# Broadcast of the per-group router scale: loads per group and half into double-buffered slots, with partition-split multiplies

A Trainium2 kernel in raw Bass, reviewed for correctness before it was run.

## The reference

~~~python
import numpy as np
import jax
import jax.numpy as jnp
def _softmax(x, axis=-1):
    return jax.nn.softmax(x, axis=axis)
def _gelu(x):
    return jax.nn.gelu(x, approximate=True)
def _silu(x):
    return jax.nn.silu(x)
def _sigmoid(x):
    return jax.nn.sigmoid(x)
def _layernorm(x, axis=-1, eps=1e-05):
    m = jnp.mean(x, axis=axis, keepdims=True)
    v = jnp.var(x, axis=axis, keepdims=True)
    return (x - m) / jnp.sqrt(v + eps)
def _scatter_add(tgt, idx, src, axis=0):
    return tgt.at[idx].add(src)
def _segment_sum(src, seg, n):
    return jax.ops.segment_sum(src, seg, n)
kernel_name = 'mk_macaron_d1_jaxref_r4_e3b5d6'
def setup_inputs(seed: int=0):
    np.random.seed(seed)
    _w = jnp.asarray
    def _L0_attn_setup():
        import jax, jax.numpy as jnp
        import numpy as np
        DIM = 512
        H = 4
        KD = 512
        VD = 256
        DK = KD // H
        DV = VD // H
        LOW = 16
        NORMALIZER = 16.0
        EPS = 1e-05
        CHUNK = 64
        B, L = (2, 1024)
        def _chunk_gla(q, k, v, gk):
            b_, h_, l_, dk = q.shape
            dv = v.shape[-1]
            nc = l_ // CHUNK
            scale = dk ** (-0.5)
            def to_chunks(t):
                d = t.shape[-1]
                return t.reshape(b_, h_, nc, CHUNK, d).transpose(2, 0, 1, 3, 4)
            qc, kc, vc, gc = map(to_chunks, (q, k, v, gk))
            mask = jnp.tril(jnp.ones((CHUNK, CHUNK), bool))
            def step(S, inp):
                qi, ki, vi, gi = inp
                b = jnp.cumsum(gi, axis=-2)
                qe = qi * jnp.exp(b) * scale
                kd = ki * jnp.exp(-b)
                A = jnp.einsum('bhcd,bhsd->bhcs', qe, kd)
                A = jnp.where(mask, A, 0.0)
                o = jnp.einsum('bhcs,bhsv->bhcv', A, vi) + jnp.einsum('bhcd,bhdv->bhcv', qe, S)
                blast = b[..., -1:, :]
                S_new = jnp.exp(blast)[..., 0, :, None] * S + jnp.einsum('bhcd,bhcv->bhdv', ki * jnp.exp(blast - b), vi)
                return (S_new, o)
            S0 = jnp.zeros((b_, h_, dk, dv), q.dtype)
            _, outs = jax.lax.scan(step, S0, (qc, kc, vc, gc))
            return outs.transpose(1, 2, 0, 3, 4).reshape(b_, h_, l_, dv)
        key = jax.random.key(seed)
        ks = jax.random.split(key, 10)
        s = 0.02
        return {'x': jax.random.normal(ks[0], (B, L, DIM), jnp.float32), 'Wq': jax.random.normal(ks[1], (DIM, KD), jnp.float32) * s, 'Wk': jax.random.normal(ks[2], (DIM, KD), jnp.float32) * s, 'Wv': jax.random.normal(ks[3], (DIM, VD), jnp.float32) * s, 'Wgk1': jax.random.normal(ks[4], (DIM, LOW), jnp.float32) * s, 'Wgk2': jax.random.normal(ks[5], (LOW, KD), jnp.float32) * s, 'bgk2': jnp.zeros((KD,), jnp.float32), 'Wg': jax.random.normal(ks[6], (DIM, VD), jnp.float32) * s, 'Wnorm': jnp.ones((DV,), jnp.float32), 'Wo': jax.random.normal(ks[7], (VD, DIM), jnp.float32) * s}
    _L0_attn_in = _L0_attn_setup()
    def _L0_ffn_setup():
        import jax, jax.numpy as jnp
        import numpy as np
        TOP_K = 8
        NEG_INF = -1000000000.0
        key = jax.random.key(seed)
        ks = jax.random.split(key, 6)
        B, S, H, I, E, G, GS = (1, 512, 512, 352, 64, 8, 8)
        sc = 0.02
        return {'hidden_states': jax.random.normal(ks[0], (B, S, H), jnp.float32), 'gate_w': jax.random.normal(ks[1], (E, H), jnp.float32) * sc, 'mask_up_w': jax.random.normal(ks[2], (G, H, GS), jnp.float32) * sc, 'gate_proj_w': jax.random.normal(ks[3], (G, I, H), jnp.float32) * sc, 'up_proj_w': jax.random.normal(ks[4], (G, I, H), jnp.float32) * sc, 'down_proj_w': jax.random.normal(ks[5], (G, H, I), jnp.float32) * sc, 'inv_map': jnp.arange(G * GS, dtype=jnp.int64).reshape(G, GS)}
    _L0_ffn_in = _L0_ffn_setup()
    _d = {'L0_attn_x': _L0_attn_in['x'], 'L0_attn_Wq': _L0_attn_in['Wq'], 'L0_attn_Wk': _L0_attn_in['Wk'], 'L0_attn_Wv': _L0_attn_in['Wv'], 'L0_attn_Wgk1': _L0_attn_in['Wgk1'], 'L0_attn_Wgk2': _L0_attn_in['Wgk2'], 'L0_attn_bgk2': _L0_attn_in['bgk2'], 'L0_attn_Wg': _L0_attn_in['Wg'], 'L0_attn_Wnorm': _L0_attn_in['Wnorm'], 'L0_attn_Wo': _L0_attn_in['Wo'], 'L0_ffn_gate_w': _L0_ffn_in['gate_w'], 'L0_ffn_mask_up_w': _L0_ffn_in['mask_up_w'], 'L0_ffn_gate_proj_w': _L0_ffn_in['gate_proj_w'], 'L0_ffn_up_proj_w': _L0_ffn_in['up_proj_w'], 'L0_ffn_down_proj_w': _L0_ffn_in['down_proj_w'], 'L0_ffn_inv_map': _L0_ffn_in['inv_map']}
    _x0 = _d['L0_attn_x']
    _d['L0_attn_x'] = jax.random.normal(jax.random.fold_in(jax.random.key(seed), 1), (2, 1024, 512), dtype=_x0.dtype)
    del _x0
    return _d
def reference(L0_attn_x, L0_attn_Wq, L0_attn_Wk, L0_attn_Wv, L0_attn_Wgk1, L0_attn_Wgk2, L0_attn_bgk2, L0_attn_Wg, L0_attn_Wnorm, L0_attn_Wo, L0_ffn_gate_w, L0_ffn_mask_up_w, L0_ffn_gate_proj_w, L0_ffn_up_proj_w, L0_ffn_down_proj_w, L0_ffn_inv_map):
    def _L0_attn_ref(x, Wq, Wk, Wv, Wgk1, Wgk2, bgk2, Wg, Wnorm, Wo):
        import jax, jax.numpy as jnp
        import numpy as np
        DIM = 512
        H = 4
        KD = 512
        VD = 256
        DK = KD // H
        DV = VD // H
        LOW = 16
        NORMALIZER = 16.0
        EPS = 1e-05
        CHUNK = 64
        B, L = (2, 1024)
        def _chunk_gla(q, k, v, gk):
            b_, h_, l_, dk = q.shape
            dv = v.shape[-1]
            nc = l_ // CHUNK
            scale = dk ** (-0.5)
            def to_chunks(t):
                d = t.shape[-1]
                return t.reshape(b_, h_, nc, CHUNK, d).transpose(2, 0, 1, 3, 4)
            qc, kc, vc, gc = map(to_chunks, (q, k, v, gk))
            mask = jnp.tril(jnp.ones((CHUNK, CHUNK), bool))
            def step(S, inp):
                qi, ki, vi, gi = inp
                b = jnp.cumsum(gi, axis=-2)
                qe = qi * jnp.exp(b) * scale
                kd = ki * jnp.exp(-b)
                A = jnp.einsum('bhcd,bhsd->bhcs', qe, kd)
                A = jnp.where(mask, A, 0.0)
                o = jnp.einsum('bhcs,bhsv->bhcv', A, vi) + jnp.einsum('bhcd,bhdv->bhcv', qe, S)
                blast = b[..., -1:, :]
                S_new = jnp.exp(blast)[..., 0, :, None] * S + jnp.einsum('bhcd,bhcv->bhdv', ki * jnp.exp(blast - b), vi)
                return (S_new, o)
            S0 = jnp.zeros((b_, h_, dk, dv), q.dtype)
            _, outs = jax.lax.scan(step, S0, (qc, kc, vc, gc))
            return outs.transpose(1, 2, 0, 3, 4).reshape(b_, h_, l_, dv)
        b_, l_, _ = x.shape
        def heads(t, d):
            return t.reshape(b_, l_, H, d).transpose(0, 2, 1, 3)
        q = heads(x @ Wq, DK)
        k = heads(x @ Wk, DK)
        v = heads(x @ Wv, DV)
        gk = heads(x @ Wgk1 @ Wgk2 + bgk2, DK)
        gk = jax.nn.log_sigmoid(gk) / NORMALIZER
        o = _chunk_gla(q, k, v, gk)
        o = o.transpose(0, 2, 1, 3)
        g = (x @ Wg).reshape(b_, l_, H, DV)
        rms = o * jax.lax.rsqrt(jnp.mean(o * o, axis=-1, keepdims=True) + EPS) * Wnorm
        o = rms * (g * jax.nn.sigmoid(g))
        return o.reshape(b_, l_, VD) @ Wo
    def _L0_ffn_ref(hidden_states, gate_w, mask_up_w, gate_proj_w, up_proj_w, down_proj_w, inv_map):
        import jax, jax.numpy as jnp
        import numpy as np
        TOP_K = 8
        NEG_INF = -1000000000.0
        B, S, H = hidden_states.shape
        x = hidden_states.reshape(-1, H)
        N = x.shape[0]
        E = gate_w.shape[0]
        scores = jax.nn.softmax(x @ gate_w.T, axis=-1)
        topk_w, topk_idx = jax.lax.top_k(scores, TOP_K)
        w_e = jnp.zeros((N, E), x.dtype).at[jnp.arange(N)[:, None], topk_idx].add(topk_w)
        flat = w_e[:, inv_map]
        scalar = flat.sum(-1)
        soft = jax.nn.softmax(jnp.where(flat == 0, NEG_INF, flat), axis=-1)
        xg = x[:, None, :] + jnp.einsum('ngi,ghi->ngh', soft, mask_up_w)
        g = jnp.einsum('ngh,gih->ngi', xg, gate_proj_w)
        u = jnp.einsum('ngh,gih->ngi', xg, up_proj_w)
        a = jax.nn.silu(g) * u
        d = jnp.einsum('ngi,ghi->ngh', a, down_proj_w)
        y = jnp.einsum('ng,ngh->nh', scalar, d)
        return y.reshape(B, S, H)
    x = L0_attn_x
    x = x + 0.5 * _L0_ffn_ref(_layernorm(x, axis=-1), L0_ffn_gate_w, L0_ffn_mask_up_w, L0_ffn_gate_proj_w, L0_ffn_up_proj_w, L0_ffn_down_proj_w, L0_ffn_inv_map)
    x = x + _L0_attn_ref(_layernorm(x, axis=-1), L0_attn_Wq, L0_attn_Wk, L0_attn_Wv, L0_attn_Wgk1, L0_attn_Wgk2, L0_attn_bgk2, L0_attn_Wg, L0_attn_Wnorm, L0_attn_Wo)
    x = x + 0.5 * _L0_ffn_ref(_layernorm(x, axis=-1), L0_ffn_gate_w, L0_ffn_mask_up_w, L0_ffn_gate_proj_w, L0_ffn_up_proj_w, L0_ffn_down_proj_w, L0_ffn_inv_map)
    return x
_drawn_inputs = setup_inputs
def setup_inputs(seed=0):
    import zlib
    import numpy as np
    out = dict(_drawn_inputs(seed))
    spreads = {'L0_attn_bgk2': (0.0, 0.8), 'L0_attn_Wnorm': (1.0, 0.6)}
    factors = {'L0_attn_Wgk1': 8.0,
     'L0_attn_Wgk2': 8.0,
     'L0_ffn_gate_w': 8.0,
     'L0_ffn_mask_up_w': 8.0,
     'L0_ffn_gate_proj_w': 6.664,
     'L0_ffn_up_proj_w': 6.701,
     'L0_ffn_down_proj_w': 6.565}
    for name, (base, spread) in spreads.items():
        noise = np.random.default_rng([zlib.crc32(name.encode()), seed]).standard_normal(out[name].shape)
        drawn = base * np.exp(spread * noise) if base else spread * noise
        out[name] = jnp.asarray(drawn.astype(out[name].dtype))
    for name, factor in factors.items():
        out[name] = (out[name] * factor).astype(out[name].dtype)
    return out
~~~

## The kernel before

This version passed the check below.

Parts that the change does not touch are left out, as marked.

~~~python
from contextlib import ExitStack
import numpy as np
import concourse.bass as bass
from concourse import mybir
ALU = mybir.AluOpType
ACT = mybir.ActivationFunctionType
AX = mybir.AxisListType
F32 = mybir.dt.float32
F32R = mybir.dt.float32r
I32 = mybir.dt.int32
P = 128
TOK = 2048
D = 512
KC = D // P
NB = 512
BLOCKS = TOK // NB
NT = NB // P
E = 64
HE = E // 2
G = 8
GS = E // G
I = 352
HALF = G * I // 2 // P
CH = 2 * HALF
TOPK = 8
H = 4
DV = 64
LOW = 16
CK = 64
NCK = NB // CK
Q = 32
NQ = P // Q
EPS = 1e-5
SCALE = float(P) ** -0.5
NORM = 1.0 / 16.0
GW = 2 * P * KC
W_LO, W_M, WW = GW, 2 * GW, 2 * GW + 2 * P
SLABS = 7
S_VG, S_QK, S_WO = 0, 2, 6
PHASES = 8
BLK = (0, 1, 2, 0, 3, 1, 2, 3)
FINAL = (False, False, False, True, False, True, True, True)
ATT = {1: 0, 2: 1, 4: 2, 5: 3}
LN_R = (0, 1, 3, 5, 6, 8, 10, 11)
LN_T = (2, 4, 7, 9)
SLOTS = 3 * CH
def phase_a(b):
    return BLK.index(b)
def att_phase(t):
    return (1, 2, 4, 5)[t]
def build(nc, x, wgu, wdn, wat, w_gate, w_mup, w_gk1, w_gk2, bgk, wnorm, inv, c_id, c_mask, c_reset, c_iota, c_rank, out):
    with ExitStack() as ctx:
        def sb(name, shape, dt=F32):
            return ctx.enter_context(nc.sbuf_tensor(name, shape, dt))
        def sem(name):
            return ctx.enter_context(nc.semaphore(name))
        scr_w = nc.dram_tensor("scr_w", (CH, P, WW), F32, kind="Internal").ap()
        scr_d = nc.dram_tensor("scr_d", (CH, P, 2 * D), F32, kind="Internal").ap()
        scr_s = nc.dram_tensor("scr_s", (2, G, NB), F32, kind="Internal").ap()
        wt = sb("wt", [P, 2, WW], F32R)
        dt = sb("dt", [P, 2, 2 * D], F32R)
        tw = sb("tw", [P, 2, 2 * GW], F32R)
        x_res = sb("x_res", [P, 3, NT, D])
        x_hi = sb("x_hi", [P, 2, NQ, KC, NT, Q], F32R)
        x_lo = sb("x_lo", [P, 2, NQ, KC, NT, Q], F32R)
        softT = sb("softT", [P, 2, 2, NB], F32R)
        s_bc = sb("s_bc", [P, 4, NB])
        a_hi = sb("a_hi", [P, 2, NT, NQ, Q], F32R)
        a_lo = sb("a_lo", [P, 2, NT, NQ, Q], F32R)
        scal = sb("scal", [P, NT, G])
        scal_sq = sb("scal_sq", [P, NT * G])
        sig = sb("sig", [P, NB])
        act_t = sb("act_t", [P, NB])
        gate_s = sb("gate_s", [P, KC, 2 * E], F32R)
        k1_s = sb("k1_s", [P, KC, P], F32R)
        gk2_s = sb("gk2_s", [P, D], F32R)
        zs = sb("zs", [P, NB], F32R)
        og = sb("og", [P, 2, 2, 2, P], F32R)
        bias = sb("bias", [P, H])
        wn = sb("wn", [P, DV])
        ident = sb("ident", [P, P])
        fold_m = sb("fold_m", [P, 2 * E])
        reset = sb("reset", [P, NB])
        perm_i = sb("perm_i", [P, E], I32)
        perm_w = sb("perm_w", [P, E])
        rank = sb("rank", [P, 2, E])
        iota = sb("iota", [P, 1])
        cut = sb("cut", [P, NT])
        stats = sb("stats", [P, NT, 6])
        mv = sb("mv", [P, NT, 2])
        ve = sb("ve", [P, NT])
        rstd = sb("rstd", [P, NT])
        shift = sb("shift", [P, NT])
        mhalf = sb("mhalf", [P, NT])
        r_m = sb("r_m", [P, NT * G])
        r_s = sb("r_s", [P, NT * G])
        top = sb("top", [P, NT, TOPK])
        tb = sb("tb", [P, 6, NB])
        b_all = sb("b_all", [P, H, NB])
        q_all = sb("q_all", [P, H, NB])
        k_all = sb("k_all", [P, H, NB])
        k2t = sb("k2t", [P, NT, P])
        scm = sb("scm", [P, 2, NT, P])
# ... lines 104 to 129 left out
        route = tb_flat[:, 5 * NT * E:5 * NT * E + NT * 2 * P].rearrange("p (t c) -> p t c", t=NT)
        lgT = tb_flat[:, 5 * NT * E + NT * 2 * P:5 * NT * E + NT * 2 * P + NB].rearrange(
            "p (i b t) -> p i b t", i=NT, b=NQ)
        gated_sq = tb_flat[:, 0:2 * NB].rearrange("p (j v b t) -> p j v b t", j=NQ, v=2, b=NQ)
        soft_hi, soft_lo = (route[:, 2 * i:2 * i + 2, 0:P].rearrange("p h (i t) -> p h i t", i=NT) for i in range(2))
        e_pos, e_neg, e_rest = tb[:, 0:2, :], tb[:, 2:4, :], tb[:, 4:6, :]
# ... lines 136 to 138 left out
        bank = [ctx.enter_context(nc.psum_tensor(f"bank{i}", [P, NB], F32)) for i in range(8)]
        YB, GB, UB, W0, W1 = bank[0:4], bank[4], bank[5], bank[6], bank[7]
        def g_bank(n):
            return YB[2 * n - 2] if n in (1, 2) else GB
        def u_bank(n):
            return YB[2 * n - 1] if n in (1, 2) else UB
        def first_w(c):
            return (wt, tw)[c % 4 // 2][:, c % 2, 0:2 * GW]
# ... lines 147 to 164 left out
        m_mm, m_raw_ok, m_top_ok, m_ok = (sem(n) for n in ("m_mm", "m_raw_ok", "m_top_ok", "m_ok"))
        s_in, st_s = [sem(f"s_in{i}") for i in range(2)], sem("st_s")
        pool_init, setup_hi, setup_lo = (sem(n) for n in ("pool_init", "setup_hi", "setup_lo"))
        zero_ok = sem("zero_ok")
        g_ok, u_ok, d_used, sig_ok, t1_ok, t2_ok, a_hi_ok, a_lo_ok, x_ok = (
            sem(n) for n in ("g_ok", "u_ok", "d_used", "sig_ok", "t1_ok", "t2_ok", "a_hi_ok", "a_lo_ok", "x_ok"))
        stats_ok, mv_ok, ve_ok, rstd_ok, xn_ok, xT_ok, sq_ok, x_hi_ok, x_lo_ok = (
            sem(n) for n in ("stats_ok", "mv_ok", "ve_ok", "rstd_ok", "xn_ok", "xT_ok", "sq_ok", "x_hi_ok", "x_lo_ok"))
# ... lines 173 to 190 left out
        x_t = x.rearrange("(b t p) d -> b p t d", p=P, t=NT)
        out_t = out.rearrange("(b t p) d -> b p t d", p=P, t=NT)
        N_CONST = 5
        def wait(eng, s, v):
            if v > 0:
                eng.wait_ge(s, v)
        def cols(i, n=P):
            return slice(i * n, (i + 1) * n)
        def xr(b):
            return x_res[:, b % 3, :, :]
        def turned(s):
            return x_lo[:, s, :, :, :, :].bitcast(F32)
        def by_quarter(a):
            return a.rearrange("p i b t -> p b i t")
        def in_order(a):
            return a.rearrange("p (b i t) -> p b i t", b=NQ, i=NT)
        def stat_slot(p):
            return 27 if p - 1 in ATT else 21
        def norm_slot(p):
            return 31 if p - 1 in ATT else 24
        def split_slot(p):
            return 36 if p - 1 in ATT else 33
        def routing_slot(p, k):
            return k if p == 0 or p - 1 not in ATT or k < 38 else (None if k == 38 else k - 1)
        def router_src(p):
            return q_all[:] if p == phase_a(3) else xr(BLK[p])
        def chunk(n):
            p, i = n // CH, n % CH
            return CH - 1 - i if p % 2 else i
        def group_rows(c):
            j, half = c // 2, c % 2
            ends = [r for r in range(32, P, 32) if (j * P + r) % I == 0]
            return [(half * (G // 2) + (j * P + r0) // I, r0, r1) for r0, r1 in zip([0] + ends, ends + [P])]
        def s_fill(n):
            return 16 * sum(len(group_rows(chunk(i))) for i in range(n % 2, n + 1, 2))
        def step_of(k):
            return {31: 5, 32: 1, 33: 2}.get(k, (k - 30) % 6)
        SPLIT = {4: S_VG, 9: S_VG + 1, 18: S_QK, 20: S_QK + 1, 24: S_QK + 2, 26: S_QK + 3, 28: S_WO}
        block = ctx.enter_context(nc.Block())
        @block.sync
        def _(sp):
            def raw_gate_up(c):
                j, half = c // 2, c % 2
                wait(sp, gu_lo_ok, c - 1)
                sp.dma_start(raw_gu[:, half, :], wgu[half, j]).then_inc(raw_gu_in[half], 16)
            def raw_down(c):
                j, half = c // 2, c % 2
                wait(sp, d_lo_ok, c - 1)
                sp.dma_start(raw_d[:, half, :], wdn[half, j]).then_inc(raw_d_in[half], 16)
            def load_w(p, i):
                n = p * CH + i
                c = chunk(n)
                half = c % 2
                if p == 1 and i < 6:
                    sp.wait_ge(st_w[c % 4], 16 * len(range(c % 4, CH, 4)))
                if p == 1 and i < 4:
                    sp.wait_ge(st_m[half], 16 * HALF)
                sp.wait_ge(u_ok, n - 1)
                sp.dma_start(wt[:, half, :].bitcast(F32), scr_w[c]).then_inc(w_in[half], 16)
            def load_d(p, i):
                n = p * CH + i
                c = chunk(n)
                half = c % 2
                if p == 1 and i < 4:
                    sp.wait_ge(st_d[half], 16 * HALF)
                sp.wait_ge(d_used, n - 1)
                sp.dma_start(dt[:, half, :].bitcast(F32), scr_d[c]).then_inc(d_in[half], 16)
            def move_soft(p, first):
# ... lines 259 to 283 left out
            for c in range(2, CH):
# ... lines 285 to 291 left out
                if c in (4, 7):
                    b = (4, 7).index(c) + 1
                    sp.dma_start(xr(b), x_t[b]).then_inc(ld_x[b], 16)
            for p in range(1, PHASES):
                for c in range(CH):
                    if c == 4 and p in ATT:
# ... lines 298 to 300 left out
                    if c > 2:
                        load_d(p, c - 1)
                    if c == (12 if p in ATT else 10) and p + 1 < PHASES:
                        move_squares(LN_R[p + 1], (p + 1) % 2)
                    if c == 17 and p + 1 < PHASES:
                        move_soft(p + 1, 0)
                    if p == 3 and c == 2:
# ... lines 308 to 316 left out
            for i in range(NT):
                sp.wait_ge(x_ok, PHASES * NT - NT + i + 1)
                sp.dma_start(out_t[3][:, i, :], xr(3)[:, i, :]).then_inc(st_last, 16)
            for i in range(NT):
# ... lines 321 to 323 left out
        def _(pool):
# ... lines 325 to 342 left out
            def first_scales():
                for i, n in ((0, 1), (1, 1), (2, 2)):
# ... lines 345 to 350 left out
                    for j in range(i, i + n):
                        nc.gpsimd.tensor_scalar(shift[:, j:j + 1], mv[:, j, 0:1], rstd[:, j:j + 1], -1.0, ALU.mult, ALU.mult).then_inc(shift_ok, 1)
            def store_w(c):
                pool.wait_ge(gu_lo_ok, c + 1)
# ... lines 355 to 366 left out
            def first_slab(t):
                if t == 0:
                    pool.wait_ge(decay_ok, 1)
                else:
                    pool.wait_ge(o_ok, t * H)
                load_t(t, S_VG)
            def attention(t, q):
# ... lines 374 to 379 left out
                nc.gpsimd.tensor_tensor(
                    gt[:].rearrange("p t (h v) -> p (t h) v", h=H), gt[:].rearrange("p t (h v) -> p (t h) v", h=H),
                    wn[:].unsqueeze(1).broadcast_to([P, NT * H, DV]), ALU.mult).then_inc(gtw_ok, 1)
                for n in range(S_QK + 2, SLABS):
                    load_t(t, n)
# ... lines 385 to 426 left out
            for q in range(1, PHASES):
# ... lines 428 to 431 left out
                if q in ATT:
                    attention(ATT[q], q)
                if q + 1 < PHASES:
                    rstd_of(LN_R[q + 1])
                if q in ATT:
                    attention_tail(ATT[q], q)
                elif q + 1 < PHASES:
                    move_soft(q + 1, 2)
        @block.scalar
        def _(act):
# ... lines 442 to 455 left out
            def t_hi(t, s):
# ... lines 457 to 462 left out
                elif t == 0:
                    act.wait_ge(u_ok, CH)
                    act.wait_ge(st_w[2 + s], 16 * len(range(2 + s, CH, 4)))
                else:
                    act.wait_ge(wo_ok, t * NT)
                copy(tw[:, n % 2, 0:GW], raw_t).then_inc(t_hi_ok, 1)
# ... lines 469 to 487 left out
            def router(p, k):
# ... lines 489 to 503 left out
                elif k == 46:
                    act.wait_ge(scalT_ok, p + 1)
                    act.dma_start(scr_s[p % 2].rearrange("g (b i t) -> b i g t", b=NQ, i=NT), scal_sq[:]).then_inc(st_s, 16)
                elif k in (49, 50) and p == 0:
                    i = k - 49
# ... lines 509 to 519 left out
            def attention(t, k, q):
# ... lines 521 to 547 left out
                elif 22 <= k <= 29:
                    h = (k - 22) // 2
                    if k % 2 == 0:
                        act.wait_ge(q_mm, t * H + h + 1)
                        wait(act, o_ok, t * H)
                        copy(q_all[:, h, :], W1[:]).then_inc(q_cp, 1)
                    else:
                        act.wait_ge(k_mm, t * H + h + 1)
                        wait(act, k2T_ok, t * H)
# ... lines 557 to 560 left out
                    h, m = (k - 30) // 6, step_of(k)
                    if m == 0:
                        act.wait_ge(k2T_ok, t * H + h + 1)
                        wait(act, upd_ok, t * H + h)
                        copy(k2t[:], W0[:].rearrange("p (t c) -> p t c", t=NT)).then_inc(k2_cp, 1)
                    elif m == 1:
                        act.wait_ge(sc_ok, t * H + h + 1)
                        wait(act, o_ok, t * H + h - 1)
                        if t == 0 and h == 0:
                            act.wait_ge(zero_ok, 3)
                        b = W0[:].rearrange("p (t c) -> p t c", t=NT)
                        copy(scm[0:CK, h % 2, :, 0:CK], b[0:CK, :, 0:CK])
                        copy(scm[CK:P, h % 2, :, CK:P], b[CK:P, :, CK:P]).then_inc(sc_cp, 1)
                if k in (40, 46, 52, 58):
                    h = (k - 40) // 6
                    act.wait_ge(o_ok, t * H + h + 1)
                    if h == 0:
                        act.wait_ge(sq_ok, LN_R[q + 1] * NT)
                    b = W0[:].rearrange("p (t c) -> p t c", t=NT)
                    copy(o_all[0:CK, :, cols(h, DV)], b[0:CK, :, 0:DV])
                    copy(o_all[CK:P, :, cols(h, DV)], b[CK:P, :, DV:2 * DV]).then_inc(o_cp, 1)
            def attention_end(t, k):
                if k in (0, 1):
                    act.wait_ge(og_in[k], 32 * (t + 1))
                    copy(ogT(t)[:, 0, :, 2 * k:2 * k + 2, :, :], ogT(t)[:, 1, :, 2 * k:2 * k + 2, :, :].bitcast(F32)).then_inc(og_hi_ok, 1)
            def pieces(n):
                q, k = n // SLOTS, n % SLOTS
                if q - 1 in ATT:
                    attention_end(ATT[q - 1], k)
                if q in ATT:
                    attention(ATT[q], k, q)
                if q + 1 < PHASES:
                    router(q + 1, k)
            def load_s(n):
                p, c = n // CH, chunk(n)
                if n % CH < 2:
                    act.wait_ge(st_s, 16 * (p + 1))
                for g, r0, r1 in group_rows(c):
                    act.dma_start(s_bc[r0:r1, n % 2, :], scr_s[p % 2, g, :].partition_broadcast(r1 - r0)).then_inc(s_in[n % 2], 16)
            def silu(n):
                act.wait_ge(g_ok, n + 1)
                wait(act, t1_ok, n)
                nc.scalar.activation(sig[:], g_bank(n)[:], ACT.Silu).then_inc(sig_ok, 1)
            def round_a(n):
                act.wait_ge(t2_ok, n + 1)
                wait(act, d_used, n - 1)
                copy(by_quarter(a_hi[:, n % 2, :, :, :]), in_order(act_t[:])).then_inc(a_hi_ok, 1)
            def decay_weights():
                act.wait_ge(ld_const, 16 * N_CONST)
                act.wait_ge(zero_ok, 1)
                k1v = k1_s[:].rearrange("p k (r a e) -> p k r a e", r=4, a=2)
                copy(k1v[:, :, :, 0, :], raw_k1.unsqueeze(2).broadcast_to([P, KC, 4, LOW]))
                copy(gk2_s[:], raw_k2).then_inc(decay_hi, 1)
            act.dma_start(ident[:], c_id).then_inc(ld_id, 16)
            act.dma_start(raw_gate, w_gate).then_inc(ld_gate, 16)
            act.dma_start(raw_mup.rearrange("p k h e -> p k (h e)"), w_mup).then_inc(ld_mup, 16)
            act.dma_start(perm_i[:], inv.partition_broadcast(P)).then_inc(ld_perm, 16)
            act.dma_start(iota[:], c_iota).then_inc(ld_perm, 16)
            act.dma_start(rank[:, 0, :], c_rank.partition_broadcast(P)).then_inc(ld_perm, 16)
            first_norm(0)
            first_norm(1)
            first_hi(0)
            first_norm(2)
            first_norm(3)
            first_hi(1)
            act.wait_ge(ld_gate, 16)
            copy(gate_s[:, :, 0:E], raw_gate).then_inc(gate_hi_ok, 1)
            first_hi(2)
            first_hi(3)
            act.wait_ge(ld_mup, 16)
            for half in range(2):
                copy(mup[:, half, :, :].rearrange("p k (r e) -> p k r e", r=4)[:, :, 0:3, :],
                     raw_mup[:, :, half, :].unsqueeze(2).broadcast_to([P, KC, 3, HE])).then_inc(setup_hi, 1)
            gu_hi(0)
            gu_hi(1)
            for k in range(37, 41):
                router(0, k)
            m_top(0)
            gu_hi(2)
            act.dma_start(raw_k1, w_gk1).then_inc(ld_const, 16)
            act.dma_start(raw_k2[0:6 * LOW, :], w_gk2).then_inc(ld_const, 16)
            act.dma_start(reset[:], c_reset).then_inc(ld_const, 16)
            act.dma_start(bias[:], bgk).then_inc(ld_const, 16)
            act.dma_start(wn[:], wnorm.partition_broadcast(P)).then_inc(ld_const, 16)
            gu_hi(3)
            router(0, 45)
            act.wait_ge(pool_init, 1)
            nc.scalar.activation(warm[:], mhalf[:, 0:1], ACT.Silu)
            router(0, 46)
            m_top(1)
            load_s(0)
            router(0, 49)
            router(0, 50)
            load_s(1)
            for p in range(PHASES):
                for c in range(CH):
                    n = p * CH + c
                    if n != 3:
                        silu(n)
                    if n == 2:
                        gu_hi(4)
                    pieces(3 * n)
                    pieces(3 * n + 1)
                    round_a(n)
                    if n == 2:
                        silu(3)
                    if n < 3:
                        m_top(n + 2)
                    elif p == 0 and 3 < c < CH - 1:
                        m_top(c + 1)
                    if n + 2 < PHASES * CH:
                        load_s(n + 2)
                    if n == 5:
                        decay_weights()
                    if p == 0:
                        d_hi(c)
                        if 1 < c < CH - 3:
                            gu_hi(c + 3)
                    pieces(3 * n + 2)
        @block.vector
        def _(dve):
            def tt(dst, a, b, op):
                return nc.vector.tensor_tensor(dst, a, b, op)
            steps = [0]
            def step(ins):
                steps[0] += 1
                ins.then_inc(dve_step, 1)
                dve.wait_ge(dve_step, steps[0])
            def bcast(ap, n):
                return ap.unsqueeze(len(ap.shape)).broadcast_to(list(ap.shape) + [n])
            def gu_lo(c):
                half = c % 2
                dve.wait_ge(gu_hi_ok, c + 1)
                w = first_w(c)
                tt(w[:, GW:2 * GW], raw_gu[:, half, :], w[:, 0:GW].bitcast(F32), ALU.subtract).then_inc(gu_lo_ok, 1)
            def d_lo(c):
                half = c % 2
                dve.wait_ge(d_hi_ok, c + 1)
                tt(dt[:, half, D:2 * D], raw_d[:, half, :], dt[:, half, 0:D].bitcast(F32), ALU.subtract).then_inc(d_lo_ok, 1)
            def t_lo(t, s):
                n = t * SLABS + s
                dve.wait_ge(t_hi_ok, n + 1)
                tt(tw[:, n % 2, GW:2 * GW], raw_t, tw[:, n % 2, 0:GW].bitcast(F32), ALU.subtract).then_inc(t_lo_ok, 1)
            def m_mask(c):
                dve.wait_ge(m_mm, c + 1)
# ... lines 706 to 708 left out
                tt(m_raw.rearrange("p (a c) -> p a c", a=2), W0[:, 0:2 * P].rearrange("p (a c) -> p a c", a=2),
                   mask[:, c // 2, :].unsqueeze(1).broadcast_to([P, 2, P]), ALU.mult).then_inc(m_raw_ok, 1)
            def m_rest(c):
                half = c % 2
# ... lines 713 to 720 left out
            def norm(r, i, src):
                dve.wait_ge(mv_ok, r * NT + i + 1)
                dve.wait_ge(rstd_ok, r * NT + i + 1)
                nc.vector.tensor_scalar(xn[:, i % 2, :], src[:, i, :], mv[:, i, 0:1], rstd[:, i:i + 1],
                                        ALU.subtract, ALU.mult).then_inc(xn_ok, 1)
            def turn_squares(r, i):
                dve.wait_ge(xn_ok, r * NT + i + 1)
# ... lines 728 to 743 left out
            def router(p, k):
# ... lines 745 to 749 left out
                if k == stat_slot(p):
                    if not FINAL[p]:
                        dve.wait_ge(ld_x[BLK[p]], 16)
                    else:
                        dve.wait_ge(x2_ok, (BLK[p] + 1) * NT)
                    stats_of(r, 0, src)
# ... lines 756 to 775 left out
                if k == 39:
# ... lines 777 to 779 left out
                    logits = W1[:].rearrange("p (t e) -> p t e", t=NT)
                    step(nc.vector.tensor_reduce(mx, logits[:, :, 0:E], AX.X, ALU.max))
                    tt(probs, logits, bcast(mx, 2 * E), ALU.subtract).then_inc(rmax_ok, 1)
                elif k == 41:
                    dve.wait_ge(exp_ok, p + 1)
                    step(nc.vector.tensor_reduce(sm, own, AX.X, ALU.add))
                    step(nc.vector.reciprocal(sm, sm))
                    step(tt(probs, probs, bcast(sm, 2 * E), ALU.mult))
                    for i in range(NT):
                        ins = nc.vector.max(top[:, i, :], own[:, i, :])
                    step(ins)
                    for i in range(NT):
                        ins = nc.vector.match_replace(r_b[:, i, :], top[:, i, :], own[:, i, :], -1.0)
                    step(ins)
                elif k == 42:
                    for i in range(NT):
                        ins = stt(r_a[:, i, :], r_b[:, i, :], top[:, i, TOPK - 1:TOPK], rank[:, 0, :], ALU.is_equal, ALU.mult)
                    step(ins)
                    step(nc.vector.tensor_reduce(cut[:], r_a, AX.X, ALU.max))
                elif k == 43:
                    step(tt(r_a, rank[:, 1:2, :].broadcast_to([P, NT, E]), bcast(cut[:], E), ALU.is_gt))
                    for i in range(NT):
                        ins = stt(r_a[:, i, :], mapped[:, i, :], top[:, i, TOPK - 1:TOPK], r_a[:, i, :], ALU.is_gt, ALU.max)
                    step(ins)
                    for i in range(NT):
                        ins = stt(r_a[:, i, :], mapped[:, i, :], top[:, i, TOPK - 1:TOPK], r_a[:, i, :], ALU.is_ge, ALU.mult)
                    step(ins)
                    step(tt(r_c, mapped, r_a, ALU.mult))
                elif k == 44:
                    sums = scal[:].rearrange("p t g -> p (t g)")
                    if p:
                        group_sums(p, sums, r_g[2])
                    step(nc.vector.tensor_scalar(r_a, r_c, 0.0, -1e9, ALU.is_equal, ALU.mult))
                    step(tt(r_a, r_a, r_c, ALU.add))
                    step(nc.vector.tensor_reduce(r_m[:], r_g[0], AX.X, ALU.max))
                    tt(r_g[1], r_g[0], bcast(r_m[:], GS), ALU.subtract).then_inc(gmax_ok, 1)
                    if p == 0:
                        group_sums(p, sums, r_g[2])
                elif k == 46:
                    dve.wait_ge(gexp_ok, p + 1)
                    step(nc.vector.tensor_reduce(r_s[:], r_g[1], AX.X, ALU.add))
                    step(nc.vector.reciprocal(r_s[:], r_s[:]))
                    step(tt(r_g[0], r_g[1], bcast(r_s[:], GS), ALU.mult))
                    soft = r_a.rearrange("p t (h e) -> p t h e", h=2)
                    if p:
# ... lines 825 to 836 left out
            def products(t, pair):
# ... lines 838 to 841 left out
                nc.vector.tensor_copy(dec[:, hs, :], e_pos.rearrange("p h (c s) -> p h c s", s=CK)[:, :, :, CK - 1])
                nc.vector.scalar_tensor_tensor(q_all[:, hs, :], q_all[:, hs, :], SCALE, e_pos, ALU.mult, ALU.mult).then_inc(qe_ok, 1)
                tt(b_all[:, hs, :], k_all[:, hs, :], e_neg, ALU.mult).then_inc(kd_ok, 1)
                tt(k_all[:, hs, :], k_all[:, hs, :], e_rest, ALU.mult).then_inc(k2_ok, 1)
            def rest(t, pair):
                hs = slice(2 * pair, 2 * pair + 2)
# ... lines 848 to 851 left out
            def state_of(t, h):
# ... lines 853 to 856 left out
                if t % 2 == 0:
                    step(nc.vector.memset(state[:, h % 2, 0, :], 0.0))
                else:
                    step(nc.vector.tensor_copy(state[:, h % 2, 0, :], carry[:, h, :]))
                dve.wait_ge(upd_ok, t * H + h + 1)
                for c in range(NCK):
                    new = state[:, h % 2, c + 1, :] if c + 1 < NCK else carry[:, h, :]
                    ins = nc.vector.scalar_tensor_tensor(new, state[:, h % 2, c, :], dec[:, h, c:c + 1], u[:, c, :], ALU.mult, ALU.add)
                    if c + 1 < NCK:
                        step(ins)
                    else:
                        ins.then_inc(state_ok, 1)
            def mean_square(t, h):
                o_h = o_all[:, :, cols(h, DV)]
                dve.wait_ge(o_cp, t * H + h + 1)
                wait(dve, og_ok, t * H + h)
                step(tt(sq[:], o_h, o_h, ALU.mult))
                step(nc.vector.tensor_reduce(ms[:], sq[:], AX.X, ALU.add))
                nc.vector.tensor_scalar(ms[:], ms[:], 1.0 / DV, EPS, ALU.mult, ALU.add).then_inc(ms_ok, 1)
            def gated(t, h):
                o_h = o_all[:, :, cols(h, DV)]
                dve.wait_ge(rr_ok, t * H + h + 1)
                step(tt(o_h, o_h, bcast(rr[:], DV), ALU.mult))
                if h == 0:
                    dve.wait_ge(gtw_ok, t + 1)
                tt(o_h, o_h, gt[:, :, cols(h, DV)], ALU.mult).then_inc(og_ok, 1)
            def attention(t, k, q):
                r, s, xb = LN_T[t], (q + 1) % 2, xr(t)
# ... lines 885 to 924 left out
                elif k in (22, 23):
                    for h in (2 * k - 44, 2 * k - 43):
                        nc.vector.tensor_tensor_scan(b_all[:, h, :], reset[:], zmin[:, h, :], 0.0, ALU.mult, ALU.add).then_inc(scan_ok, 1)
                elif k == 24:
                    rest(t, 0)
# ... lines 930 to 957 left out
                        tt(xr(t)[:, i, :], (W0, W1)[i % 2][:], xr(t)[:, i, :], ALU.add).then_inc(x2_ok, 1)
            def flush(p):
                xb = xr(BLK[p])
                if p == phase_a(3):
                    dve.wait_ge(ld_x[4], 16)
                elif FINAL[p]:
                    dve.wait_ge(x2_ok, (BLK[p] + 1) * NT)
                elif p:
                    dve.wait_ge(ld_x[BLK[p]], 16)
                for i in range(NT):
                    if i + 1 < NT:
                        dve.wait_ge(y_ok, p * (NT - 1) + i + 1)
                    else:
                        dve.wait_ge(d_used, (p + 1) * CH)
                    nc.vector.scalar_tensor_tensor(xb[:, i, :], YB[i][:], 0.5, xb[:, i, :], ALU.mult, ALU.add).then_inc(x_ok, 1)
            def pieces(n):
                q, k = n // SLOTS, n % SLOTS
                if q == PHASES:
                    return
                if k == 2 and q:
                    flush(q - 1)
                if q - 1 in ATT:
                    attention_end(ATT[q - 1], k)
                if q in ATT:
                    attention(ATT[q], k, q)
                if q + 1 < PHASES:
                    router(q + 1, k)
            def gate(n):
                dve.wait_ge(u_ok, n + 1)
                wait(dve, a_lo_ok, n)
                dve.wait_ge(sig_ok, n + 1)
                tt(act_t[:], u_bank(n)[:], sig[:], ALU.mult).then_inc(t1_ok, 1)
                dve.wait_ge(t1_ok, n + 1)
                dve.wait_ge(s_in[n % 2], s_fill(n))
                tt(act_t[:], s_bc[:, n % 2, :], act_t[:], ALU.mult).then_inc(t2_ok, 1)
            def rest_a(n):
                dve.wait_ge(t2_ok, n + 1)
                dve.wait_ge(a_hi_ok, n + 1)
                tt(by_quarter(a_lo[:, n % 2, :, :, :]), in_order(act_t[:]), by_quarter(a_hi[:, n % 2, :, :, :]).bitcast(F32),
                   ALU.subtract).then_inc(a_lo_ok, 1)
            def decay_rests():
                dve.wait_ge(decay_hi, 1)
                k1v = k1_s[:].rearrange("p k (r a e) -> p k r a e", r=4, a=2)
                tt(k1v[:, :, :, 1, :], raw_k1.unsqueeze(2).broadcast_to([P, KC, 4, LOW]), k1v[:, :, :, 0, :].bitcast(F32), ALU.subtract)
                rows = slice(4 * LOW, 6 * LOW)
                tt(gk2_s[rows, :], raw_k2[rows, :], gk2_s[rows, :].bitcast(F32), ALU.subtract).then_inc(decay_ok, 1)
            def first_stats(i):
                dve.wait_ge(ld_x0[i], 16)
                stats_of(LN_R[0], i, xr(0))
            for i in range(NT):
                first_stats(i)
            for i in range(NT):
                first_low(i)
                if i == 1:
                    dve.wait_ge(gate_hi_ok, 1)
                    tt(gate_s[:, :, E:2 * E], raw_gate, gate_s[:, :, 0:E].bitcast(F32), ALU.subtract).then_inc(gate_ok, 1)
            dve.wait_ge(setup_hi, 2)
            for half in range(2):
                mp = mup[:, half, :, :].rearrange("p k (r e) -> p k r e", r=4)
                tt(mp[:, :, 3, :], raw_mup[:, :, half, :], mp[:, :, 0, :].bitcast(F32), ALU.subtract).then_inc(setup_lo, 1)
            gu_lo(0)
            dve.wait_ge(ld_perm, 48)
            dve.wait_ge(ld_id, 16)
            tt(fold_m[:, 0:E], ident[:, 0:E], ident[:, E:P], ALU.add)
            step(nc.vector.tensor_copy(perm_w[:], perm_i[:]))
            step(nc.vector.tensor_scalar(rank[:, 1, :], perm_w[:], 0.0, float(E), ALU.is_lt, ALU.mult))
            step(tt(perm_w[:], perm_w[:], rank[:, 1, :], ALU.add))
            nc.vector.tensor_scalar(rank[:, 1, :], perm_w[:], -1.0, float(E), ALU.mult, ALU.add)
            nc.vector.tensor_scalar(fold_m[:, E:2 * E], perm_w[:], iota[:, 0:1], None, ALU.is_equal).then_inc(fold_ok, 1)
            gu_lo(1)
# ... lines 1028 to 1038 left out
            gu_lo(3)
            for p in range(PHASES):
                for c in range(CH):
                    n = p * CH + c
# ... lines 1043 to 1066 left out
                    pieces(3 * n + 3)
            flush(PHASES - 1)
        @block.tensor
        def _(pe):
# ... lines 1071 to 1085 left out
            def router(p, k):
# ... lines 1087 to 1097 left out
                elif k == 38:
                    if p:
                        pe.wait_ge(rmax_ok, p)
                        done = sum(q < p - 1 for q in ATT)
                        wait(pe, x2_ok, done * NT)
                        if p - 1 in ATT:
# ... lines 1104 to 1115 left out
                elif k in (49, 50) and p == 0:
                    i = k - 49
                    pe.wait_ge(route_ok, 1)
                    if i == 0:
                        pe.wait_ge(rmax_ok, 1)
                    else:
                        pe.wait_ge(m_raw_ok, 2)
                    for j in range(NT):
                        ins = nc.tensor.transpose((W1, W0)[i][:, cols(j)], route[:, j, cols(i)], ident[:])
                    ins.then_inc(routeT_ok, 1)
            def attention(t, k, q):
                r, s = LN_T[t], (q + 1) % 2
                def slab(s):
                    n = t * SLABS + s
                    pe.wait_ge(t_lo_ok, n + 1)
                    w = tw[:, n % 2, :].rearrange("p (a k c) -> p a k c", a=2, k=2 if s < S_QK else KC)
                    return w[:, 0, :, :], w[:, 1, :, :]
                if k in (13, 14, 15, 16):
                    i = k - 13
                    if i == 0:
                        pe.wait_ge(x_lo_ok, (r + 1) * NT)
                        if t:
                            pe.wait_ge(x2_ok, t * NT)
                        else:
                            pe.wait_ge(m_raw_ok, CH)
                    else:
                        pe.wait_ge(gt_ok, t * NT + i)
                    for kk in range(KC):
# ... lines 1144 to 1263 left out
            def loaded(p, i):
                if p == 0:
                    pe.wait_ge(gu_lo_ok, i + 1)
                elif i > 1:
                    pe.wait_ge(w_in[chunk(p * CH + i) % 2], 16 * ((p - 1) * (HALF - 1) + i // 2))
            def down(n):
                p, i = n // CH, n % CH
# ... lines 1271 to 1304 left out
            for p in range(PHASES):
# ... lines 1306 to 1309 left out
                for i in range(CH):
# ... lines 1311 to 1323 left out
                    if n > 2:
                        pe.wait_ge(t1_ok, n if n > 3 else 1)
                        main(UB, P, p, c)
                    if p == 0:
# ... lines 1328 to 1345 left out
def kernel(**inputs):
# ... lines 1347 to 1364 left out
    arrays = {
# ... lines 1366 to 1372 left out
        "w_gk2": np.tile(f["attn_Wgk2"], (6, 1)),
# ... lines 1374 to 1384 left out
    args = [nc.dram_tensor(k, v.shape, mybir.dt.from_np(v.dtype), kind="ExternalInput").ap() for k, v in arrays.items()]
    out = nc.dram_tensor("out", (TOK, D), F32, kind="ExternalOutput").ap()
# ... lines 1387 to 1390 left out
~~~

## The change

Each feed-forward chunk multiplies its activations by a per-group scale that is broadcast from `scr_s` across partitions. Instead of reloading the scale rows for every chunk, the new code loads each group's scale once per phase to all 128 partitions and keeps it for every chunk of that group. `s_bc` becomes two slots for each half, filled two groups ahead, and a slot is refilled after the last chunk that reads it. A chunk that straddles two groups multiplies its partition ranges separately, which cuts the number of DMAs on the Activation queue.

~~~diff
--- before.py
+++ after.py
@@ -63,9 +63,9 @@
         x_res = sb("x_res", [P, 3, NT, D])
         x_hi = sb("x_hi", [P, 2, NQ, KC, NT, Q], F32R)
         x_lo = sb("x_lo", [P, 2, NQ, KC, NT, Q], F32R)
         softT = sb("softT", [P, 2, 2, NB], F32R)
-        s_bc = sb("s_bc", [P, 4, NB])
+        s_bc = sb("s_bc", [P, 2, 2, NB])
         a_hi = sb("a_hi", [P, 2, NT, NQ, Q], F32R)
         a_lo = sb("a_lo", [P, 2, NT, NQ, Q], F32R)
         scal = sb("scal", [P, NT, G])
         scal_sq = sb("scal_sq", [P, NT * G])
@@ -220,10 +220,16 @@
         def group_rows(c):
             j, half = c // 2, c % 2
             ends = [r for r in range(32, P, 32) if (j * P + r) % I == 0]
             return [(half * (G // 2) + (j * P + r0) // I, r0, r1) for r0, r1 in zip([0] + ends, ends + [P])]
-        def s_fill(n):
-            return 16 * sum(len(group_rows(chunk(i))) for i in range(n % 2, n + 1, 2))
+        def s_number(n, g):
+            p, i = n // CH, g % (G // 2)
+            return p * (G // 2) + (G // 2 - 1 - i if p % 2 else i)
+        def s_last(n):
+            now = {s_number(n, g) for g, _, _ in group_rows(chunk(n))}
+            return sorted(now if n + 2 >= (n // CH + 1) * CH else now - {s_number(n + 2, g) for g, _, _ in group_rows(chunk(n + 2))})
+        def s_parts(c):
+            return [(g, a, b) for g, r0, r1 in group_rows(c) for a, b in (((32, 64), (64, P)) if (r0, r1) == (32, P) else ((r0, r1),))]
         def step_of(k):
             return {31: 5, 32: 1, 33: 2}.get(k, (k - 30) % 6)
         SPLIT = {4: S_VG, 9: S_VG + 1, 18: S_QK, 20: S_QK + 1, 24: S_QK + 2, 26: S_QK + 3, 28: S_WO}
         block = ctx.enter_context(nc.Block())
@@ -590,14 +596,14 @@
                 if q in ATT:
                     attention(ATT[q], k, q)
                 if q + 1 < PHASES:
                     router(q + 1, k)
-            def load_s(n):
-                p, c = n // CH, chunk(n)
-                if n % CH < 2:
+            def load_s(half, m):
+                p, i = m // (G // 2), m % (G // 2)
+                if i == 0:
                     act.wait_ge(st_s, 16 * (p + 1))
-                for g, r0, r1 in group_rows(c):
-                    act.dma_start(s_bc[r0:r1, n % 2, :], scr_s[p % 2, g, :].partition_broadcast(r1 - r0)).then_inc(s_in[n % 2], 16)
+                g = half * (G // 2) + (G // 2 - 1 - i if p % 2 else i)
+                act.dma_start(s_bc[:, half, m % 2, :], scr_s[p % 2, g, :].partition_broadcast(P)).then_inc(s_in[half], 16)
             def silu(n):
                 act.wait_ge(g_ok, n + 1)
                 wait(act, t1_ok, n)
                 nc.scalar.activation(sig[:], g_bank(n)[:], ACT.Silu).then_inc(sig_ok, 1)
@@ -647,12 +653,14 @@
             act.wait_ge(pool_init, 1)
             nc.scalar.activation(warm[:], mhalf[:, 0:1], ACT.Silu)
             router(0, 46)
             m_top(1)
-            load_s(0)
+            for half in range(2):
+                load_s(half, 0)
             router(0, 49)
             router(0, 50)
-            load_s(1)
+            for half in range(2):
+                load_s(half, 1)
             for p in range(PHASES):
                 for c in range(CH):
                     n = p * CH + c
                     if n != 3:
@@ -667,10 +675,11 @@
                     if n < 3:
                         m_top(n + 2)
                     elif p == 0 and 3 < c < CH - 1:
                         m_top(c + 1)
-                    if n + 2 < PHASES * CH:
-                        load_s(n + 2)
+                    for m in s_last(n):
+                        if m + 2 < PHASES * (G // 2):
+                            load_s(chunk(n) % 2, m + 2)
                     if n == 5:
                         decay_weights()
                     if p == 0:
                         d_hi(c)
@@ -987,10 +996,13 @@
                 wait(dve, a_lo_ok, n)
                 dve.wait_ge(sig_ok, n + 1)
                 tt(act_t[:], u_bank(n)[:], sig[:], ALU.mult).then_inc(t1_ok, 1)
                 dve.wait_ge(t1_ok, n + 1)
-                dve.wait_ge(s_in[n % 2], s_fill(n))
-                tt(act_t[:], s_bc[:, n % 2, :], act_t[:], ALU.mult).then_inc(t2_ok, 1)
+                c = chunk(n)
+                dve.wait_ge(s_in[c % 2], 16 * (1 + max(s_number(n, g) for g, _, _ in group_rows(c))))
+                for g, r0, r1 in s_parts(c):
+                    ins = tt(act_t[r0:r1, :], s_bc[r0:r1, c % 2, s_number(n, g) % 2, :], act_t[r0:r1, :], ALU.mult)
+                ins.then_inc(t2_ok, 1)
             def rest_a(n):
                 dve.wait_ge(t2_ok, n + 1)
                 dve.wait_ge(a_hi_ok, n + 1)
                 tt(by_quarter(a_lo[:, n % 2, :, :, :]), in_order(act_t[:]), by_quarter(a_hi[:, n % 2, :, :, :]).bitcast(F32),
~~~

## The check

The check is the build for the chip, then a run in the instruction-level simulator with its race detector on. The run must end, and the outputs must be finite and agree with the reference within bounds. The ways it can end:

A. it passes
B. a data race: two accesses to the same memory (SBUF, PSUM or DRAM) that nothing orders, a PSUM bank conflict among them
C. a semaphore race: a wait that different increments can meet, or an increment or clear that is not ordered with a wait and can change what the wait sees
D. deadlock or hang: instructions wait on each other for ever, whether the build finds the cycle, the simulator stops, or the run times out
E. NaN or inf turns up in an output or on the way
F. wrong values: finite, but they differ from the reference by more than the check allows
G. a read of memory that was never written or still holds another tile's data, or an access out of bounds
H. the build refuses the kernel: no space, an operand or instruction that the hardware rules do not allow, or a check of the builder such as low-precision accumulation
I. the chip stops the program with an error

## The review, before the run

**Numbering and slots.** A half holds 1408 rows in 11 chunks. Group edges fall at (j=2, r=96), (j=5, r=64) and (j=8, r=32). In order of use, the positions read are {0},{0},{0,1},{1},{1},{1,2},{2},{2},{2,3},{3},{3}. Odd phases give the same sequence, because both the chunk and the group order reverse. `s_number` and `load_s` agree on g in both directions. `s_last` retires positions 0, 1, 2, 3 at steps 2, 5, 8, 10, so loads leave in order m = 2, 3, 4, 5 per half. Safe.

**Slot reuse.** `load_s(chunk(n) % 2, m + 2)` follows `round_a(n)`, which waits `t2_ok >= n + 1`. The DVE reads of slot m%2 are then finished. Safe.

**Partition splits.** The ranges are 0:96, 96:128, 0:64, 64:128 and 0:32. The range 32:128 is cut into 32:64 and 64:128. Both SBUF inputs start at the same partition. Only the last part increments `t2_ok`, but the parts are disjoint and on one engine. The passing code already uses that form (`ins = nc.vector.max(...)` in a loop, then `step(ins)`). Safe.

**`st_s` and DRAM.** The first load of phase p is now issued at step 8 of phase p-1, which is i=16 or 17. The store in `router(p, 46)` is issued at slot 46 or 47, which is i=15, so ACT does not wait on a DMA that it has yet to issue. `scr_s[p % 2]` is rewritten one phase after its last read, and that read was waited for by DVE and passed to ACT through `t2_ok`. Safe.

**`s_in`, the place that deserves the least trust.** Before the change, a new load on `s_in[n % 2]` was issued only after `t2_ok` proved that the previous count had been consumed. Where two DMAs ran together, `s_fill` waited for their sum. Now one semaphore per half serves two slots that fill at the same time.

- Start: ACT issues `load_s(0, 0)`, later `load_s(0, 1)`, both adding 16 to `s_in[0]`. Only `router(0, 49)` and `router(0, 50)` stand between them, and what is shown of that step is routing work, with no sign of a wait on `s_in`.
- `gate(0)` waits `s_in[0] >= 16*(1+0) = 16`. It first waits `sig_ok`, which `silu(0)` raises after both loads in ACT program order. Both DMAs can therefore be in flight at that wait, and up to 32 increments may arrive. Sixteen of them need not be those of m=0. Half 1 has the same fault at n=1.
- Each phase boundary repeats it. Step 8 waits 64 and then m=4 is issued. Steps 9 and 10 wait only 64 again, and m=5 is issued after step 10. Step 0 of the next phase waits 80 while m=4 and m=5 may both be pending towards 96.
- Inside a phase it is clean. Step 2 waits 32 before m=2 is issued, step 5 waits 48 before m=3, and step 8 waits 64.

The Trainium skill's "DMA: Bandwidth & Descriptors" says that a DMA's 16 increments come from engines that finish independently. Two DMAs in flight on one semaphore can therefore satisfy the earlier threshold before the earlier data has landed, and it asks for one semaphore per in-flight slot. Issue order on the ACT queue does not close this. The rest of the kernel respects the rule: `ld_x0[i]` is per tile, `raw_gu_in[half]` is guarded by `gu_lo_ok`, and `ld_const` and `ld_perm` are waited at their totals.

The race detector should report the wait on `s_in`. If it trusts queue order, the values are right and the kernel passes. A separate semaphore for each half and slot would repair it.

**Other.** `s_bc` keeps its size, and the arithmetic per element is the same. An alias of slots 2 and 3 in the omitted lines would matter, but none is visible.

Chances: A 17, B 8, C 68, D 1, E 1, F 2, G 1, H 2, I 0.

Forecast: C.

## The result

The version failed with a semaphore race.

~~~text
SemaphoreRace: DVE (I-3629) waits for semaphore $153 s_in0 >= 16, which can be met by Activation (I-1501) (incremented it to 16) and also by Activation (I-1508) (incremented it to 32): on hardware the wait may pass after either.
~~~

## The repair

A later version passed the same check. Against the failing version:

~~~diff
--- before.py
+++ after.py
@@ -157,19 +157,19 @@
         w_in = [sem(f"w_in{i}") for i in range(2)]
         d_in = [sem(f"d_in{i}") for i in range(2)]
         st_w = [sem(f"st_w{i}") for i in range(4)]
         st_m = [sem(f"st_m{i}") for i in range(2)]
         st_d = [sem(f"st_d{i}") for i in range(2)]
         st_out, st_last = [sem(f"st_out{i}") for i in range(NT)], sem("st_last")
         gu_hi_ok, gu_lo_ok, d_hi_ok, d_lo_ok, t_hi_ok, t_lo_ok = (
             sem(n) for n in ("gu_hi_ok", "gu_lo_ok", "d_hi_ok", "d_lo_ok", "t_hi_ok", "t_lo_ok"))
         m_mm, m_raw_ok, m_top_ok, m_ok = (sem(n) for n in ("m_mm", "m_raw_ok", "m_top_ok", "m_ok"))
-        s_in, st_s = [sem(f"s_in{i}") for i in range(2)], sem("st_s")
+        s_in, st_s = [[sem(f"s_in{h}_{i}") for i in range(2)] for h in range(2)], sem("st_s")
         pool_init, setup_hi, setup_lo = (sem(n) for n in ("pool_init", "setup_hi", "setup_lo"))
         zero_ok = sem("zero_ok")
         g_ok, u_ok, d_used, sig_ok, t1_ok, t2_ok, a_hi_ok, a_lo_ok, x_ok = (
             sem(n) for n in ("g_ok", "u_ok", "d_used", "sig_ok", "t1_ok", "t2_ok", "a_hi_ok", "a_lo_ok", "x_ok"))
         stats_ok, mv_ok, ve_ok, rstd_ok, xn_ok, xT_ok, sq_ok, x_hi_ok, x_lo_ok = (
             sem(n) for n in ("stats_ok", "mv_ok", "ve_ok", "rstd_ok", "xn_ok", "xT_ok", "sq_ok", "x_hi_ok", "x_lo_ok"))
         sq_in = [sem(f"sq_in{i}") for i in range(2)]
         soft_in = [sem(f"soft_in{i}") for i in range(2)]
         logit_ok, logit_cp, folded, rmax_ok, exp_ok, gmax_ok, gexp_ok, route_ok, routeT_ok, route_cp = (
@@ -596,19 +596,19 @@
                 if q in ATT:
                     attention(ATT[q], k, q)
                 if q + 1 < PHASES:
                     router(q + 1, k)
             def load_s(half, m):
                 p, i = m // (G // 2), m % (G // 2)
                 if i == 0:
                     act.wait_ge(st_s, 16 * (p + 1))
                 g = half * (G // 2) + (G // 2 - 1 - i if p % 2 else i)
-                act.dma_start(s_bc[:, half, m % 2, :], scr_s[p % 2, g, :].partition_broadcast(P)).then_inc(s_in[half], 16)
+                act.dma_start(s_bc[:, half, m % 2, :], scr_s[p % 2, g, :].partition_broadcast(P)).then_inc(s_in[half][m % 2], 16)
             def silu(n):
                 act.wait_ge(g_ok, n + 1)
                 wait(act, t1_ok, n)
                 nc.scalar.activation(sig[:], g_bank(n)[:], ACT.Silu).then_inc(sig_ok, 1)
             def round_a(n):
                 act.wait_ge(t2_ok, n + 1)
                 wait(act, d_used, n - 1)
                 copy(by_quarter(a_hi[:, n % 2, :, :, :]), in_order(act_t[:])).then_inc(a_hi_ok, 1)
             def decay_weights():
@@ -992,19 +992,21 @@
                 if q + 1 < PHASES:
                     router(q + 1, k)
             def gate(n):
                 dve.wait_ge(u_ok, n + 1)
                 wait(dve, a_lo_ok, n)
                 dve.wait_ge(sig_ok, n + 1)
                 tt(act_t[:], u_bank(n)[:], sig[:], ALU.mult).then_inc(t1_ok, 1)
                 dve.wait_ge(t1_ok, n + 1)
                 c = chunk(n)
-                dve.wait_ge(s_in[c % 2], 16 * (1 + max(s_number(n, g) for g, _, _ in group_rows(c))))
+                for g, _, _ in group_rows(c):
+                    m = s_number(n, g)
+                    dve.wait_ge(s_in[c % 2][m % 2], 16 * (m // 2 + 1))
                 for g, r0, r1 in s_parts(c):
                     ins = tt(act_t[r0:r1, :], s_bc[r0:r1, c % 2, s_number(n, g) % 2, :], act_t[r0:r1, :], ALU.mult)
                 ins.then_inc(t2_ok, 1)
             def rest_a(n):
                 dve.wait_ge(t2_ok, n + 1)
                 dve.wait_ge(a_hi_ok, n + 1)
                 tt(by_quarter(a_lo[:, n % 2, :, :, :]), in_order(act_t[:]), by_quarter(a_hi[:, n % 2, :, :, :]).bitcast(F32),
                    ALU.subtract).then_inc(a_lo_ok, 1)
             def decay_rests():
~~~

## Why

The fault lies in two lines together. `load_s` adds to one semaphore for a half, `.then_inc(s_in[half], 16)`, while its destination `s_bc[:, half, m % 2, :]` has two slots that can fill at the same time. `gate` then waits on that one semaphore with `dve.wait_ge(s_in[c % 2], 16 * (1 + max(...)))`.

**The reported wait.** Before the main loop the Activation engine issues `load_s(0, 0)`, then `load_s(1, 0)`, then `router(0, 49)` and `router(0, 50)`, then `load_s(0, 1)` and `load_s(1, 1)`. The first and third of these loads add 16 each to `s_in[0]`, which brings it to 16 and to 32. Those are the two increments in the message.

For half 0 in phase 0, the first two steps (n=0 and n=2) read only position 0, so they wait for 16*(1+0) = 16. No other wait on `s_in[0]` has that value. In `gate(0)` the wait follows `dve.wait_ge(sig_ok, n + 1)`, and `silu(0)` comes after all four loads on Activation. Both DMAs on `s_in[0]` may then be pending, and nothing makes the load of m=1 wait until the count of 16 has been consumed. A wait for 16 can thus be met by increments of either, as the tool says: "on hardware the wait may pass after either". The message does not tell n=0 from n=2.

**Why the earlier version passed.** There `load_s(n + 2)` was issued after `round_a(n)`, which waits `act.wait_ge(t2_ok, n + 1)`. That signal follows the wait for fill n on the same semaphore. Where a chunk needed two DMAs, `s_fill` waited for their sum. No wait could be met by a later fill.

**Other places with the same form.** `s_in[1]` has the same pair of opening loads and the same wait for 16 at n=1. At each phase boundary, m=4 is issued after step 8 of a half and m=5 after step 10, while the next wait after 64 is for 80 at step 0 of the next phase. The loads towards 80 and 96 can be in flight together. The message printed names one wait, so these places follow from the code alone.

**The repair.** The declaration `[[sem(f"s_in{h}_{i}") ...` gives one semaphore to each half and slot. `.then_inc(s_in[half][m % 2], 16)` ties each load to the semaphore of its slot. `gate` now waits, for each group it reads, on `s_in[c % 2][m % 2]` for `16 * (m // 2 + 1)`: slot m%2 has had m//2 + 1 fills by then. A straddling chunk reads two slots, and the loop waits on the semaphore of each; the group with the lower `m` had already been waited for at the chunks before it in the same half.

The next load on a semaphore is m+2. It is issued only after `t2_ok` shows that the last chunk reading m has finished, and that chunk had waited for fill m. Each semaphore therefore never has two loads in flight. This is a cure and not a way to silence the check: each wait now proves that the data of its own slot has landed. It keeps the early loads and the order of issue.

Every changed line in the repair belongs to this one fix. The numbering, `s_last`, the partition splits and the shape of `s_bc` are untouched, and the repaired version passed with them.

**Not settled.** The report does not show whether the simulator's values would have been right without the race detector, nor whether the waits for half 1 and the phase boundaries would have been reported in turn.

## On a chip

It can do harm on a chip: `gate` may multiply by a slot of `s_bc` that has not fully landed, which gives wrong scales in some partitions and no error. This rests on the Trainium skill's "DMA: Bandwidth & Descriptors", which says that a DMA's increments come from engines finishing independently, that DMAs issued from one engine need not complete in order, and that stale partitions were seen on trn2 when two DMAs in flight shared a semaphore. This kernel itself was not run on a chip.

## The review in hindsight

The forecast was right, on the right line and with the numbers of the report. The deciding step was to ask what had proved each earlier count consumed: "Before the change, a new load on `s_in[n % 2]` was issued only after `t2_ok` proved that the previous count had been consumed." It then showed that the opening loads lack this, with 16 awaited and up to 32 possible, and used `sig_ok` to place both loads before the wait.

It also separated the clean steps inside a phase from the phase boundary, and it proposed the repair that later passed: a semaphore for each half and slot.

One small slip: "Only `router(0, 49)` and `router(0, 50)` stand between them" leaves out `load_s(1, 0)`, which also lies between the two loads of half 0. That load adds to `s_in[1]`, so the argument stands.

Its doubt about an alias of slots 2 and 3 of `s_bc` was rightly kept low: the repaired version passed with the same buffer.

## What to carry to other kernels

When a change makes a buffer prefetch deeper, count the DMAs that can be in flight on each semaphore at every wait, starting with the loads issued before the loop and those issued across a phase boundary. If a later load can be issued before the earlier one has landed, a wait for the earlier count does not prove that the earlier data has landed. Give each slot its own semaphore, count fills per slot, and check that a slot's next load cannot be issued before the wait for its last fill has passed; or wait for the sum of everything in flight. With a semaphore per slot, a consumer that reads two slots needs to know that both have landed: here `gate` waits on both.
